# A change to a kernel

A Trainium2 kernel in Tile for eight cores. Each change is traced through the code before it is run; then its result is given, and at the end why.

## The inputs

From the reference program:

~~~python
kernel_name = 'mk_adaln_d1_jaxref_r2_58bae6'
_drawn_inputs = setup_float32
def setup_float32(seed: int=0):
    np.random.seed(seed)
    _w = jnp.asarray
    def _L0_attn_setup():
        import jax, jax.numpy as jnp
        import numpy as np
        B, T, D, H = (4, 512, 512, 16)
        key = jax.random.key(0)
        ks = jax.random.split(key, 7)
        x = jax.random.normal(ks[0], (B, T, D), dtype=jnp.float32)
        scale = 0.02
        Wq = jax.random.normal(ks[1], (D, D), dtype=jnp.float32) * scale
        Wk = jax.random.normal(ks[2], (D, D), dtype=jnp.float32) * scale
        Wv = jax.random.normal(ks[3], (D, D), dtype=jnp.float32) * scale
        bq = jax.random.normal(ks[4], (D,), dtype=jnp.float32) * scale
        bk = jax.random.normal(ks[5], (D,), dtype=jnp.float32) * scale
        bv = jax.random.normal(ks[6], (D,), dtype=jnp.float32) * scale
        temperature = jnp.ones((H, 1, 1), dtype=jnp.float32)
        return {'x': x, 'Wq': Wq, 'bq': bq, 'Wk': Wk, 'bk': bk, 'Wv': Wv, 'bv': bv, 'temperature': temperature}
    _L0_attn_in = _L0_attn_setup()
    def _L0_ffn_setup():
        import jax, jax.numpy as jnp
        import numpy as np
        CAPACITY_FACTOR = 0.5
        key = jax.random.key(0)
        ks = jax.random.split(key, 5)
        B, S, D, F = (4, 2048, 512, 2048)
        scale_in = 1.0 / np.sqrt(D)
        scale_ff = 1.0 / np.sqrt(F)
        return {'hidden_states': jax.random.normal(ks[0], (B, S, D), dtype=jnp.float32), 'w_router': jax.random.normal(ks[1], (D,), dtype=jnp.float32) * scale_in, 'W1': jax.random.normal(ks[2], (D, F), dtype=jnp.float32) * scale_in, 'b1': jnp.zeros((F,), dtype=jnp.float32), 'W2': jax.random.normal(ks[3], (F, D), dtype=jnp.float32) * scale_ff, 'b2': jnp.zeros((D,), dtype=jnp.float32)}
    _L0_ffn_in = _L0_ffn_setup()
    _L0_c = _w((lambda *s: np.random.randn(*s).astype(np.float32) * 0.05)(8, 512))
    _L0_wmod = _w((lambda *s: np.random.randn(*s).astype(np.float32) * 0.05)(512, 6 * 512) * 512 ** (-0.5))
    _d = {'L0_attn_x': _L0_attn_in['x'], 'L0_attn_Wq': _L0_attn_in['Wq'], 'L0_attn_bq': _L0_attn_in['bq'], 'L0_attn_Wk': _L0_attn_in['Wk'], 'L0_attn_bk': _L0_attn_in['bk'], 'L0_attn_Wv': _L0_attn_in['Wv'], 'L0_attn_bv': _L0_attn_in['bv'], 'L0_attn_temperature': _L0_attn_in['temperature'], 'L0_ffn_w_router': _L0_ffn_in['w_router'], 'L0_ffn_W1': _L0_ffn_in['W1'], 'L0_ffn_b1': _L0_ffn_in['b1'], 'L0_ffn_W2': _L0_ffn_in['W2'], 'L0_ffn_b2': _L0_ffn_in['b2'], 'L0_c': _L0_c, 'L0_wmod': _L0_wmod}
    _x0 = _d['L0_attn_x']
    _d['L0_attn_x'] = jax.random.normal(jax.random.fold_in(jax.random.key(0), 1), (8, 1024, 512), dtype=_x0.dtype)
    del _x0
    return _d
def setup_float32(seed=0):
    import zlib
    import numpy as np
    out = dict(_drawn_inputs(seed))
    spreads = {'L0_attn_temperature': (1.0, 0.6), 'L0_ffn_b1': (0.0, 0.8), 'L0_ffn_b2': (0.0, 0.711)}
    factors = {'L0_attn_Wq': 6.634,
     'L0_attn_bq': 8.0,
     'L0_attn_Wk': 7.442,
     'L0_attn_bk': 8.0,
     'L0_attn_Wv': 7.631,
     'L0_attn_bv': 8.0}
    for name, (base, spread) in spreads.items():
        noise = np.random.default_rng([zlib.crc32(name.encode()), seed]).standard_normal(out[name].shape)
        drawn = base * np.exp(spread * noise) if base else spread * noise
        out[name] = jnp.asarray(drawn.astype(out[name].dtype))
    for name, factor in factors.items():
        out[name] = (out[name] * factor).astype(out[name].dtype)
    return out
def setup_inputs():
    return {k: jnp.asarray(v).astype(jnp.bfloat16) for k, v in setup_float32(0).items()}
~~~

## The kernel

This version passes the check below.

~~~python
from concourse import mybir
import concourse.bass as bass
from concourse.mybir import AluOpType as Op, ActivationFunctionType as AF, AxisListType as AX, EngineType as ET
F32 = mybir.dt.float32
BF = mybir.dt.bfloat16
F16 = mybir.dt.float16
NB, H, DH, T, D, F = 8, 16, 32, 1024, 512, 2048
ALL8 = [list(range(8))]
def input_shard_spec():
    ax = ("core_a", "core_b", "hbm")
    return {
        "L0_attn_x": (None, ax, None),
        "L0_attn_temperature": (ax, None, None),
    }
def kernel(tc, ins, outs):
    with (
        tc.sbuf_pool(name="const", bufs=1) as cp,
        tc.sbuf_pool(name="b1", bufs=1) as b1,
        tc.sbuf_pool(name="b2", bufs=2) as b2,
        tc.sbuf_pool(name="b3", bufs=3) as b3,
        tc.sbuf_pool(name="b4", bufs=4) as b4,
        tc.sbuf_pool(name="b5", bufs=5) as b5,
        tc.sbuf_pool(name="ep", bufs=22) as ep,
        tc.sbuf_pool(name="st", bufs=8) as st,
        tc.psum_pool(name="ps", bufs=3) as ps,
        tc.psum_pool(name="pm", bufs=1) as pm,
        tc.tile_pool(name="dr", bufs=1, space=bass.MemoryType.DRAM) as dr,
        tc.tile_pool(name="dr2", bufs=2, space=bass.MemoryType.DRAM) as dr2,
    ):
        Body(tc, tc.nc, ins, outs[0], cp, b1, b2, b3, b4, b5, ep, st, ps, pm, dr, dr2).run()
class Thread:
    def __init__(self, gen):
        self.gen, self.tag, self.bank = gen, None, None
class Body:
    def __init__(self, tc, nc, ins, out, cp, b1, b2, b3, b4, b5, ep, st, ps, pm, dr, dr2):
        self.__dict__.update(locals())
        self.X = ins["L0_attn_x"]
    def free(self, kind):
        self.lock[kind] = None
    def advance(self, t):
        tag = next(t.gen, "end")
        if tag == "end":
            self.threads.remove(t)
        t.tag = tag
    def lights(self, slot=None):
        for t in list(self.threads):
            if t.tag == slot:
                self.advance(t)
    def pick(self, kind, only=None):
        for t in sorted(self.threads, key=lambda t: t.pri):
            if only not in (None, t):
                continue
            tag = (t.tag or "").rstrip("-")
            if tag in (kind, "any") and self.lock[kind] in (None, t):
                self.lock[kind] = t
                t.bank = kind
                cost = 0.3 if t.tag.endswith("-") else 1.0
                self.advance(t)
                return cost
        return 0
    def units(self, budget=2.0):
        budget -= self.pick("mf")
        budget -= self.pick("mp")
        while budget > 0:
            c = self.pick("mf", self.ft) or (self.pick("mp", self.ft) if self.extra else 0)
            if not c:
                return
            budget -= c
    def copy(self, out, in_):
        if self.burst:
            self.nc.vector.tensor_copy(out, in_)
        else:
            self.nc.scalar.activation(out, in_, AF.Copy)
    def spawn(self, gen, pri=1):
        t = Thread(gen)
        t.pri = pri
        self.threads.append(t)
        return t
    def bank(self, kind, dt=F32, shape=(128, 512)):
        return self.pm.tile(list(shape), dt, name=kind)
    def load_wmod(self, s):
        self.wmod[s] = []
        for k in range(0, 4, 2):
            t = self.ep.tile([128, 2, D], BF, name="e")
            self.nc.sync.dma_start(t[:], self.ins["L0_wmod"][k * 128:(k + 2) * 128, s * D:(s + 1) * D].rearrange("(k p) n -> p k n", p=128))
            self.wmod[s] += [t[:, 0, :], t[:, 1, :]]
    def setup(self):
        nc, cp, ins = self.nc, self.cp, self.ins
        sy = nc.sync
        cc = cp.tile([8, D], BF, name="cc")
        sy.dma_start(cc[:], ins["L0_c"][:, :])
        self.load_x(0)
        self.load_wmod(1)
        self.load_wmod(0)
        self.W = {}
        for n in ("Wk", "Wv", "Wq"):
            t = cp.tile([128, 4, D], BF, name=n)
            sy.dma_start(t[:], ins["L0_attn_" + n][:, :].rearrange("(k p) n -> p k n", p=128))
            self.W[n] = t
        self.bm = cp.tile([128, 5, D], BF, name="bm")
        nc.gpsimd.memset(self.bm[:], 0.0)
        for i, n in enumerate(("L0_attn_bv", "L0_ffn_b2", "L0_attn_bq", "L0_attn_bk")):
            sy.dma_start(self.bm[0:1, i, :], ins[n][:].unsqueeze(0))
        sy.dma_start(self.bm[0:1, 4, :], ins["L0_ffn_b1"][3 * D:4 * D].unsqueeze(0))
        self.load_x(1)
        for i in (2, 3, 4, 5):
            self.load_wmod(i)
        tb = cp.tile([128, 2], BF, name="tb")
        nc.scalar.dma_start(tb[:], ins["L0_attn_temperature"][:, :, :].rearrange("h a b -> (h a b)").partition_broadcast(128))
        bk = cp.tile([128, D], BF, name="bk")
        nc.scalar.dma_start(bk[:], ins["L0_attn_bk"][:].partition_broadcast(128))
        idf = self.idf = cp.tile([128, 128], F32, name="idf")
        nc.gpsimd.memset(idf[:], 0.0)
        nc.gpsimd.affine_select(out=idf[:], in_=idf[:], compare_op=Op.not_equal, fill=1.0, base=0,
                                pattern=[[-1, 128]], channel_multiplier=1)
        self.idb = cp.tile([32, 32], BF, name="idb")
        nc.vector.tensor_copy(self.idb[:], idf[0:32, 0:32])
        self.idh = cp.tile([128, 128], F16, name="idh")
        nc.vector.tensor_copy(self.idh[:], idf[:])
        self.mhalf = cp.tile([128, 1], F32, name="mhalf")
        nc.gpsimd.memset(self.mhalf[:], -0.5)
        self.ones_b = cp.tile([128, 128], BF, name="ones_b")
        nc.gpsimd.memset(self.ones_b[:], 1.0)
        self.ones_f = cp.tile([128, 128], F32, name="ones_f")
        nc.gpsimd.memset(self.ones_f[:], 1.0)
        self.tmp = cp.tile([128, 1], F32, name="tmp")
        for q in range(0, 128, 32):
            nc.gpsimd.tensor_copy(self.tmp[q:q + 32, :], tb[q:q + 32, (q // 32) % 2:(q // 32) % 2 + 1])
        self.bkt = cp.tile([128, D], F32, name="bkt")
        nc.gpsimd.tensor_scalar(self.bkt[:], bk[:], self.tmp[:], None, Op.mult)
        pt = self.bank("mf", BF, (128, 4, 8))
        for k in range(4):
            nc.tensor.transpose(pt[:, k, :], cc[:, k * 128:(k + 1) * 128], self.idb[0:8, 0:8])
        P0 = self.ps.tile([128, 2, 512], F32, name="S")
        warm = cp.tile([128, 512], BF, name="warm")
        nc.vector.memset(warm[:], 0.0)
        for _ in range(8):
            nc.tensor.matmul(P0[:, 0, :], warm[:, 0:128], warm[:], start=True, stop=True)
        th = cp.tile([128, 4, 8], F32, name="th")
        nc.scalar.activation(th[:], pt[:], AF.Tanh, scale=0.5)
        c32 = cp.tile([128, 4, 8], F32, name="c32")
        nc.vector.tensor_scalar(c32[:], pt[:], 0.5, None, Op.mult)
        sil = cp.tile([128, 4, 8], F32, name="sil")
        nc.vector.scalar_tensor_tensor(sil[:], th[:], 1.0, c32[:], Op.add, Op.mult)
        cT = self.cT = cp.tile([128, 4, 2, 8], F16, name="cT")
        nc.vector.tensor_copy(cT[:, :, 0, :], sil[:])
        nc.vector.tensor_tensor(cT[:, :, 1, :], sil[:], cT[:, :, 0, :], Op.subtract)
        mv, rs = self.stats(self.xt[0][:])
        xn = self.b1.tile([128, D], F32, name="xn")
        nc.vector.tensor_scalar(xn[:], self.xt[0][:], mv[:, 0:1], rs[:], Op.subtract, Op.mult)
        for s in (1, 0):
            self.mod_bcast(P0[:, s, :], 0, s)
        xm = self.b1.tile([128, D], F32, name="xm")
        nc.vector.scalar_tensor_tensor(xm[:], P0[:, 1, :], 1.0, xn[:], Op.add, Op.mult)
        h0 = self.b2.tile([128, D], F16, name="h16")
        nc.vector.tensor_tensor(h0[:], xm[:], P0[:, 0, :], Op.add)
        return h0
    def mod_bcast(self, p, b, s):
        for k in range(4):
            self.nc.tensor.matmul(p, self.cT[:, k, 0, b:b + 1].broadcast_to([128, 128]), self.wmod[s][k],
                                  start=(k == 0), stop=(k == 3))
    def setup2(self):
        nc, cp, ins = self.nc, self.cp, self.ins
        sy = nc.sync
        self.modd = self.dr.tile([8, 6 * D], F16, name="modd")
        brow = cp.tile([20, 128], BF, name="brow")
        todo = [2, 3, 1, 0, 4, 5]
        for i, s in enumerate(todo):
            p = None
            for v in ((0, 1) if s in (2, 5) else (0,)):
                yield "mf"
                if p is None:
                    p = self.bank("mf")
                for k in range(4):
                    nc.tensor.matmul(p[0:8, :], self.cT[:, k, v, :], self.wmod[s][k],
                                     start=(k == 0 and v == 0), stop=(k == 3 and (v == 1 or s not in (2, 5))))
            yield None
            r = self.b4.tile([8, D], F16, name="modr")
            if s in (1, 4):
                nc.vector.tensor_scalar(r[:], p[0:8, :], 1.0, None, Op.add)
            elif s in (2, 5):
                raw = self.b1.tile([8, D], F32, name="raw")
                ab = self.b1.tile([8, D], F32, name="mab")
                sg = self.b1.tile([8, D], F32, name="msg")
                nc.vector.tensor_copy(raw[:], p[0:8, :])
                nc.gpsimd.tensor_scalar(sg[:], raw[:], 0.0, -0.5, Op.is_ge, Op.add)
                nc.gpsimd.tensor_tensor(ab[:], raw[:], sg[:], Op.mult)
                nc.gpsimd.tensor_scalar(ab[:], ab[:], 4.0, 0.5, Op.mult, Op.max)
                nc.gpsimd.tensor_tensor(r[:], ab[:], sg[:], Op.mult)
            else:
                nc.vector.tensor_copy(r[:], p[0:8, :])
            self.free("mf")
            sy.dma_start(self.modd[:, s * D:(s + 1) * D], r[:])
            self.mod_ready.add(s)
            if i == 1:
                sy.dma_start(brow[0:16, :], ins["L0_ffn_b1"][:].rearrange("(f p) -> f p", p=128))
                sy.dma_start(brow[16:20, :], ins["L0_ffn_w_router"][:].rearrange("(f p) -> f p", p=128))
        yield "mf"
        p = self.bank("mf", BF, (128, 20))
        nc.tensor.transpose(p[:], brow[:], self.idb[0:20, 0:20])
        yield None
        self.bc = cp.tile([128, 20], BF, name="bc")
        nc.vector.tensor_copy(self.bc[:], p[:])
        self.free("mf")
        io = cp.tile([128, 8], F32, name="io")
        nc.gpsimd.iota(io[:], pattern=[[128, 8]], base=0, channel_multiplier=0, allow_small_or_imprecise_dtypes=True)
        self.tie = cp.tile([128, 128], F32, name="tie")
        nc.gpsimd.iota(self.tie[:], pattern=[[1, 2], [2, 64]], base=0, channel_multiplier=0,
                       allow_small_or_imprecise_dtypes=True)
        ioc = cp.tile([128, 1], F32, name="ioc")
        pid = nc.gpsimd.partition_id()
        nc.gpsimd.tensor_scalar(ioc[:], io[:, bass.ds(pid, 1)], 1.0, None, Op.mult)
        nc.gpsimd.tensor_scalar(self.tie[:], self.tie[:], ioc[:], -1e-7, Op.add, Op.mult)
        self.W1 = cp.tile([128, 4, F], BF, name="W1")
        self.W2 = cp.tile([128, 16, D], BF, name="W2")
        for k in range(4):
            yield None
            sy.dma_start(self.W1[:, k, :], ins["L0_ffn_W1"][k * 128:(k + 1) * 128, :])
        for k in range(0, 16, 4):
            yield None
            sy.dma_start(self.W2[:, k:k + 4, :], ins["L0_ffn_W2"][k * 128:(k + 4) * 128, :].rearrange("(k p) n -> p k n", p=128))
        self.w_ready = True
    def load_x(self, b):
        t = self.b4.tile([128, D], BF, name="xt")
        for a in range(2):
            self.nc.sync.dma_start(t[a * 64:(a + 1) * 64, :],
                                   self.X[b, :, :].rearrange("(q a) c -> a q c", a=2)[a])
        self.xt[b] = t
    def load_mod(self, b, part):
        lo, hi = ((0, 2), (2, 5), (5, 6))[part]
        t = (self.b5 if part == 2 else self.b2).tile([128, hi - lo, D], F16, name=f"mod{part}")
        self.nc.sync.dma_start(t[:], self.modd[b, lo * D:hi * D].rearrange("(s c) -> s c", c=D).partition_broadcast(128))
        return t
    def stats(self, src):
        nc, st = self.nc, self.st
        s6 = st.tile([128, 6], F32, name="s6")
        mv = st.tile([128, 2], F32, name="mv")
        rs = st.tile([128, 1], F32, name="rs")
        nc.vector.bn_stats(s6[:], src)
        nc.vector.bn_aggr(mv[:], s6[:])
        nc.gpsimd.tensor_scalar(rs[:], mv[:, 1:2], 1e-5, None, Op.add)
        nc.gpsimd.tensor_tensor(rs[:], rs[:], self.mhalf[:], Op.pow)
        return mv, rs
    def norm(self, src, mv, rs, scale, shift, pool, name, fast=False):
        nc = self.nc
        eng = nc.vector if fast or self.burst else nc.gpsimd
        xn = self.b1.tile([128, D], F32, name="xn")
        eng.tensor_scalar(xn[:], src, mv[:, 0:1], rs[:], Op.subtract, Op.mult)
        xm = self.b1.tile([128, D], F32, name="xm")
        eng.tensor_tensor(xm[:], xn[:], scale, Op.mult)
        h = pool.tile([128, D], F16, name=name)
        eng.tensor_tensor(h[:], xm[:], shift, Op.add)
        return h
    def transposes(self, h):
        p = self.bank("mp", F16, (128, 4, 128))
        for k in range(4):
            self.nc.tensor.transpose(p[:, k, :], h[:, k * 128:(k + 1) * 128], self.idh[:])
        return p
    def prologue(self, b, h=None):
        nc = self.nc
        if b == 1:
            xt = self.xt[1]
            mv, rs = self.stats(xt[:])
            xn = self.b1.tile([128, D], F32, name="xn")
            nc.vector.tensor_scalar(xn[:], xt[:], mv[:, 0:1], rs[:], Op.subtract, Op.mult)
            yield "mp"
            p = self.bank("mp")
            self.mod_bcast(p[:], 1, 1)
            yield None
            xm = self.b1.tile([128, D], F32, name="xm")
            nc.vector.scalar_tensor_tensor(xm[:], p[:], 1.0, xn[:], Op.add, Op.mult)
            self.free("mp")
            yield "mp"
            p = self.bank("mp")
            self.mod_bcast(p[:], 1, 0)
            yield None
            h = self.b2.tile([128, D], F16, name="h16")
            nc.vector.tensor_tensor(h[:], xm[:], p[:], Op.add)
            self.free("mp")
        elif b > 1:
            while not {0, 1} <= self.mod_ready:
                yield None
            xt = self.xt[b]
            m = self.load_mod(b, 0)
            yield "B"
            mv, rs = self.stats(xt[:])
            yield None
            while b in (5, 7) and not self.burst and self.pos in (4, 5, 6):
                yield None
            h = self.norm(xt[:], mv, rs, m[:, 1, :], m[:, 0, :], self.b2, "h16")
            for _ in range(2):
                yield None
        if b == 0:
            self.load_x(2)
            self.load_x(3)
        yield "mp-"
        p = self.transposes(h)
        yield None
        hT = self.b2.tile([128, 4, 128], F16, name="hT")
        self.copy(hT[:], p[:])
        self.free("mp")
        yield "mp"
        p = self.bank("mp")
        for k in range(4):
            nc.tensor.matmul(p[:], hT[:, k, :], self.W["Wk"][:, k, :], start=(k == 0), stop=(k == 3 and b == 0))
        if b > 0:
            nc.tensor.matmul(p[:], self.ones_b[:], self.bm[:, 3, :], start=False, stop=True)
        yield None
        K = self.b2.tile([128, D], F16, name="K")
        if b == 0:
            nc.vector.scalar_tensor_tensor(K[:], p[:], self.tmp[:], self.bkt[:], Op.mult, Op.add)
        elif self.burst:
            nc.vector.tensor_scalar(K[:], p[:], self.tmp[:], None, Op.mult)
        else:
            nc.scalar.activation(K[:], p[:], AF.Copy, scale=self.tmp[:])
        self.free("mp")
        K2 = self.b2.tile([128, D], F16, name="K2")
        if b == 0:
            p = self.ps.tile([128, 2, 512], F32, name="S")[:, 0, :]
            for k in range(4):
                for a in range(2):
                    nc.tensor.matmul(p[a * 64:a * 64 + 64, :], hT[:, k, 64 - a * 64:128 - a * 64], self.W["Wk"][:, k, :],
                                     start=(k == 0), stop=(k == 3), tile_position=(0, a * 64))
            nc.vector.scalar_tensor_tensor(K2[:], p, self.tmp[:], self.bkt[:], Op.mult, Op.add)
        else:
            nc.sync.dma_start(K2[64:128, :], K[0:64, :])
            nc.sync.dma_start(K2[0:64, :], K[64:128, :])
        yield "mp"
        p = self.bank("mp")
        for k in range(4):
            nc.tensor.matmul(p[:], hT[:, k, :], self.W["Wv"][:, k, :], start=(k == 0), stop=False)
        nc.tensor.matmul(p[:], self.ones_b[:], self.bm[:, 0, :], start=False, stop=True)
        yield None
        V = self.b2.tile([128, D], F16, name="V")
        self.copy(V[:], p[:])
        self.free("mp")
        self.blk[b] = dict(K=K, K2=K2, V=V)
        yield "mp"
        p = self.bank("mp", F32, (128, 4, 128))
        for j in range(4):
            for k in range(4):
                nc.tensor.matmul(p[:, j, :], self.W["Wq"][:, k, j * 128:(j + 1) * 128], hT[:, k, :],
                                 start=(k == 0), stop=False)
            nc.tensor.matmul(p[:, j, :], self.bm[:, 2, j * 128:(j + 1) * 128], self.ones_b[:],
                             start=False, stop=True)
        yield None
        qT = self.b2.tile([128, 4, 128], BF, name="qT")
        self.copy(qT[:], p[:])
        self.free("mp")
        self.blk[b]["qT"] = qT
    def s_mm(self, g):
        nc = self.nc
        b, i = divmod(g, 16)
        a, j, h = i // 8, (i // 2) % 4, i % 2
        B = self.blk[b]
        S = self.ps.tile([128, 2, 512], F32, name="S")
        for sh in range(2):
            src = B["K"] if sh == a else B["K2"]
            q = sh * 64 + h * 32
            nc.tensor.matmul(S[:, sh, :], src[q:q + 32, j * 128:(j + 1) * 128], B["V"][q:q + 32, :],
                             start=True, stop=True, tile_position=(q, 0))
        self.S[g] = S
    def s_max(self, g):
        m = self.st.tile([128, 1], F32, name="mx")
        self.nc.vector.tensor_reduce(m[:], self.S[g][:], AX.XY, Op.max, negate=True)
        self.mx[g] = m
    def s_exp(self, g):
        b, i = divmod(g, 16)
        if i == 0:
            self.Z[b] = self.b2.tile([128, 16], F32, name="Z")
            self.E[b] = []
        e = self.ep.tile([128, 2, 512], BF, name="e")
        self.nc.scalar.activation(e[:].rearrange("p a b -> p (a b)"), self.S[g][:].rearrange("p a b -> p (a b)"), AF.Exp,
                                  bias=self.mx[g][:], accum_out=self.Z[b][:, i:i + 1])
        self.E[b].append(e)
        del self.S[g], self.mx[g]
    def qz(self, b, eng):
        nc = self.nc
        rz = self.b2.tile([128, 16], F32, name="rz")
        nc.vector.reciprocal(rz[:], self.Z[b][:])
        qz = self.b2.tile([128, 2, 4, 2, 32], BF, name="qz")
        for a in range(2):
            for h in range(2):
                eng.tensor_tensor(
                    qz[:, a, :, h, :], self.blk[b]["qT"][:, :, a * 64 + h * 32:a * 64 + h * 32 + 32],
                    rz[:].rearrange("p (a j h) -> p a j h", a=2, j=4)[:, a, :, h].unsqueeze(2).broadcast_to([128, 4, 32]), Op.mult)
        return qz
    def pv(self, b, p, qz, a):
        for j in range(4):
            for h in range(2):
                for sh in range(2):
                    q = sh * 64 + h * 32
                    self.nc.tensor.matmul(p[q:q + 32, :], qz[:, a, j, h, :], self.E[b][a * 8 + j * 2 + h][:, sh, :],
                                          start=(a == 0 and j == 0), stop=(a == 1 and j == 3), tile_position=(0, q))
    def score_mm(self, p, h2T):
        for k in range(4):
            self.nc.tensor.matmul(p[:, 0:128], self.bc[:, 16 + k:17 + k].broadcast_to([128, 128]), h2T[:, k, :],
                                  start=(k == 0), stop=(k == 3))
    def score(self, p, direct=False):
        nc = self.nc
        st = self.b1.tile([128, 128], F32, name="sct")
        nc.vector.tensor_tensor(st[:], p[:, 0:128], self.tie[:], Op.add)
        sc = self.st.tile([128, 1], F32, name="sc")
        dg = self.b1.tile([128, 128], F32, name="dg")
        nc.vector.tensor_tensor_reduce(dg[:], st[:], self.idf[:], 1.0, 0.0, Op.mult, Op.add, sc[:])
        nsc = self.st.tile([128, 1], F32, name="nsc")
        if direct:
            nc.vector.tensor_scalar(nsc[:], sc[:], -1.0, None, Op.mult)
            rb = self.b1.tile([128, 8, 128], F32, name="rb")
            with self.tc.collective(replica_groups=ALL8, shared_outs=[rb[:]], sems=1) as cc:
                inc = cc.remote_dma_broadcast_einops(rb[:], st[:], remote_sem=cc.sems[0], repeat="R p f -> S p R f")
                cc.wait_inc(cc.sems[0], inc, acquire=[rb[:]])
            return sc, nsc, rb[:].rearrange("p r f -> p (r f)")
        rows = self.dr2.tile([1, 8, 128], F32, name="rows")
        with self.tc.collective(replica_groups=ALL8, shared_outs=[rows[:]], sems=1) as cc:
            inc = cc.remote_dma_broadcast_einops(rows[:], st[0:1, :], remote_sem=cc.sems[0], repeat="R p f -> S p R f")
            cc.wait_inc(cc.sems[0], inc, acquire=[rows[:]])
        nc.gpsimd.tensor_scalar(nsc[:], sc[:], -1.0, None, Op.mult)
        return sc, nsc, rows
    def load_rows(self, rows):
        rb = self.b1.tile([128, 8 * 128], F32, name="rb")
        self.nc.sync.dma_start(rb[:], rows[0, :, :].rearrange("r f -> (r f)").partition_broadcast(128))
        return rb[:]
    def sigma(self, sc):
        sig = self.st.tile([128, 1], F32, name="sig")
        self.nc.scalar.activation(sig[:], sc[:], AF.Tanh, scale=0.5)
        return sig
    def rank(self, rb, nsc):
        sm = self.st.tile([128, 1], F32, name="sm")
        self.nc.scalar.activation(rb, rb, AF.Sign, bias=nsc[:], accum_out=sm[:])
        return sm
    def coef(self, sm, sig):
        nc = self.nc
        ct = self.st.tile([128, 1], F32, name="ct")
        nc.vector.tensor_scalar(ct[:], sm[:], 0.0, 0.5, Op.is_lt, Op.mult)
        coef = self.st.tile([128, 1], F32, name="coef")
        nc.vector.scalar_tensor_tensor(coef[:], sig[:], 1.0, ct[:], Op.add, Op.mult)
        return coef
    def epilogue(self, b):
        nc = self.nc
        B = self.blk[b]
        qz = self.qz(b, nc.vector if b == 0 else nc.gpsimd)
        while len(self.mod_ready) < 6:
            yield None
        M = self.load_mod(b, 1)
        gb = self.load_mod(b, 2)[:, 0, :]
        yield None
        yield "mp"
        p = self.bank("mp")
        self.pv(b, p, qz, 0)
        yield "mp"
        self.pv(b, p, qz, 1)
        yield None
        t = self.b1.tile([128, D], F32, name="agt")
        nc.vector.tensor_tensor(t[:], p[:], M[:, 0, :], Op.mult)
        self.free("mp")
        x2 = self.b5.tile([128, D], F32, name="x2")
        nc.gpsimd.tensor_tensor(x2[:], t[:], self.xt[b][:], Op.add)
        yield "B"
        mv, rs = self.stats(x2[:])
        yield None
        if b + 4 < NB:
            self.load_x(b + 4)
        h = self.norm(x2[:], mv, rs, M[:, 2, :], M[:, 1, :], self.b5, "h2")
        yield None
        yield "mp-"
        p = self.transposes(h)
        yield None
        h2T = self.b3.tile([128, 4, 128], F16, name="h2T")
        self.copy(h2T[:], p[:])
        self.free("mp")
        B.update(h2T=h2T, h2=h, x2=x2, gb=gb)
        yield "mp-"
        p = self.bank("mp")
        self.score_mm(p, h2T)
        yield "B"
        sc, nsc, rows = self.score(p)
        self.free("mp")
        yield None
        sig = self.sigma(sc)
        yield None
        yield None
        rb = self.load_rows(rows)
        yield None
        yield None
        yield "B"
        sm = self.rank(rb, nsc)
        yield "B"
        B["coef"] = self.coef(sm, sig)
    def ff1_mm(self, p, h2T, u, bias=False):
        for f in range(4):
            for k in range(4):
                self.nc.tensor.matmul(p[:, f, :], self.W1[:, k, (u * 4 + f) * 128:(u * 4 + f + 1) * 128], h2T[:, k, :],
                                      start=(k == 0), stop=(k == 3 and not bias))
            if bias:
                self.nc.tensor.matmul(p[:, f, :], self.bm[:, 4, f * 128:f * 128 + 128], self.ones_b[:],
                                      start=False, stop=True)
    def ff1_add(self, g, p, u):
        self.nc.vector.tensor_tensor(g[:, u * 4:u * 4 + 4, :], p,
                                     self.bc[:, u * 4:u * 4 + 4].unsqueeze(2).broadcast_to([128, 4, 128]), Op.add)
    def ff2_mm(self, p, g, u):
        for f in range(u * 4, u * 4 + 4):
            self.nc.tensor.matmul(p[:], g[:, f, :], self.W2[:, f, :], start=(f == 0), stop=False)
        if u == 3:
            self.nc.tensor.matmul(p[:], self.ones_b[:], self.bm[:, 1, :], start=False, stop=True)
    def ff1(self, b):
        nc = self.nc
        while "h2T" not in self.blk[b]:
            yield None
        B = self.blk[b]
        g = B["g"] = self.b2.tile([128, 16, 128], F16, name="g")
        pend = []
        for u in range(4):
            yield "any" if not pend else ("mf" if pend[0][2] == "mp" else "mp")
            kind = self.ft.bank
            p = self.bank(kind, F32, (128, 4, 128))
            self.ff1_mm(p, B["h2T"], u, u == 3)
            pend.append((u, p, kind))
            if self.extra and len(pend) < 2 and u < 3:
                continue
            yield None
            for u_, p_, kind_ in pend:
                if u_ == 3:
                    nc.scalar.activation(g[:, 12:16, :], p_[:], AF.Copy)
                else:
                    self.ff1_add(g, p_[:], u_)
                self.free(kind_)
            pend = []
    def ff2(self, b):
        B = self.blk[b]
        for u in range(4):
            yield "mf"
            if u == 0:
                p = self.bank("mf")
            self.ff2_mm(p, B["g"], u)
        yield None
        while "coef" not in B:
            yield None
        self.send(b, self.combine(b, p, self.nc.gpsimd))
        self.free("mf")
    def combine(self, b, p, eng):
        nc = self.nc
        B = self.blk[b]
        w = self.b1.tile([128, D], F32, name="w")
        fin = self.b2.tile([128, D], BF, name="fin")
        w2 = self.b1.tile([128, D], F32, name="w2")
        nc.vector.scalar_tensor_tensor(w[:], p[:], B["coef"][:], B["h2"][:], Op.mult, Op.add)
        eng.tensor_tensor(w2[:], w[:], B["gb"], Op.mult)
        eng.tensor_tensor(fin[:], w2[:], B["x2"][:], Op.add)
        return fin
    def send(self, b, fin):
        ev = self.b2.tile([128, 8, D], BF, name="ev")
        with self.tc.collective(replica_groups=ALL8, shared_outs=[ev[:]], sems=1) as cc:
            inc = cc.remote_dma_broadcast_einops(ev[:], fin[:], remote_sem=cc.sems[0], repeat="R p f -> S p R f")
            cc.wait_inc(cc.sems[0], inc, acquire=[ev[:]])
        self.spawn(self.write(b, ev))
    def write(self, b, ev):
        for _ in range(4):
            yield None
        for a in range(2):
            self.nc.sync.dma_start(self.out[b, :, :].rearrange("(r q a) c -> a q r c", r=8, a=2)[a],
                                   ev[a * 64:(a + 1) * 64, :, :])
        yield None
    def finish(self, p, coef, gb, r):
        nc = self.nc
        C = D // 2
        w = self.b1.tile([128, 2, C], F32, name="w")
        fin = self.b2.tile([128, 2, C], BF, name="fin")
        ev = self.b2.tile([128, 2, 8, C], BF, name="ev")
        for c in range(2):
            cs = slice(c * C, (c + 1) * C)
            nc.vector.scalar_tensor_tensor(w[:, c, :], p[c], coef[:], gb[:, cs], Op.mult, Op.mult)
            nc.vector.tensor_tensor(fin[:, c, :], w[:, c, :], r[:, cs], Op.add)
        with self.tc.collective(replica_groups=ALL8, shared_outs=[ev[:]], sems=2) as cc:
            inc = [cc.remote_dma_broadcast_einops(ev[:, c, :, :], fin[:, c, :], remote_sem=cc.sems[c], repeat="R p f -> S p R f")
                   for c in range(2)]
            for c in range(2):
                cc.wait_inc(cc.sems[c], inc[c], acquire=[ev[:, c, :, :]])
        for c in range(2):
            for a in range(2):
                (nc.scalar if a else nc.sync).dma_start(
                    self.out[NB - 1, :, c * C:(c + 1) * C].rearrange("(r q a) c -> a q r c", r=8, a=2)[a],
                    ev[a * 64:(a + 1) * 64, c, :, :])
    def ffn(self):
        nc = self.nc
        while not self.w_ready:
            yield None
        for grp, pos in (((0, 1), 4), ((2, 3), 4), ((4, 5), 2)):
            for b in grp:
                while b not in self.blk:
                    yield None
                yield from self.ff1(b)
            while self.pos < pos:
                yield None
            yield "B"
            self.burst = True
            for b in grp:
                g = self.blk[b]["g"][:].rearrange("p f t -> p (f t)")
                nc.scalar.activation(g, g, AF.Gelu_apprx_tanh)
            for b in grp:
                yield from self.ff2(b)
                if b >= 4 and "g" not in self.blk[NB - 2] and (b == 5 or "h2T" in self.blk[NB - 2]):
                    yield from self.ff1(NB - 2)
    def tail(self):
        nc = self.nc
        gelu = AF.Gelu_apprx_tanh
        def bank():
            return self.ps.tile([128, 2, 512], F32, name="S")[:, 0, :]
        b6, b7 = NB - 2, NB - 1
        B6 = self.blk[b6]
        M = self.load_mod(b7, 1)
        gb = self.load_mod(b7, 2)[:, 0, :]
        self.lights()
        self.lights("B")
        while self.ft in self.threads or self.lock["mp"]:
            self.lights()
            self.lights("B")
            self.pick("mf")
            self.pick("mp")
        qz = self.qz(b7, nc.vector)
        p = self.bank("mp")
        self.pv(b7, p, qz, 0)
        self.pv(b7, p, qz, 1)
        g6 = B6["g"]
        for u in range(0, 4, 2):
            gs = g6[:, u * 4:u * 4 + 8, :]
            nc.scalar.activation(gs, gs, gelu)
        pf = self.bank("mf")
        for u in range(4):
            self.ff2_mm(pf, g6, u)
        t = self.b1.tile([128, D], F32, name="agt")
        nc.vector.tensor_tensor(t[:], p[:], M[:, 0, :], Op.mult)
        x2 = self.b5.tile([128, D], F32, name="x2")
        nc.vector.tensor_tensor(x2[:], t[:], self.xt[b7][:], Op.add)
        mv, rs = self.stats(x2[:])
        while "coef" not in B6:
            self.lights()
            self.lights("B")
        h = self.norm(x2[:], mv, rs, M[:, 2, :], M[:, 1, :], self.b5, "h2", True)
        fin6 = self.combine(b6, pf, nc.vector)
        pt = self.transposes(h)
        h2T = self.b3.tile([128, 4, 128], F16, name="h2T")
        nc.scalar.activation(h2T[:], pt[:], AF.Copy)
        self.lights()
        p = self.bank("mp")
        self.score_mm(p, h2T)
        P = [bank(), bank(), bank(), self.bank("mf")]
        P = [p_.rearrange("p (f t) -> p f t", f=4) if u < 3 else p_[:].rearrange("p (f t) -> p f t", f=4) for u, p_ in enumerate(P)]
        for u in range(4):
            self.ff1_mm(P[u], h2T, u)
        sc, nsc, rb = self.score(p, True)
        self.send(b6, fin6)
        sig = self.sigma(sc)
        g7 = self.b2.tile([128, 16, 128], F16, name="g")
        for u in range(4):
            self.ff1_add(g7, P[u], u)
            gs = g7[:, u * 4:u * 4 + 4, :]
            nc.scalar.activation(gs, gs, gelu)
            if u == 1:
                sm = self.rank(rb, nsc)
            if u == 2:
                coef = self.coef(sm, sig)
        C = D // 2
        p = [bank()[:, 0:C] for c in range(2)]
        for c in range(2):
            for f in range(16):
                nc.tensor.matmul(p[c], g7[:, f, :], self.W2[:, f, c * C:(c + 1) * C], start=(f == 0), stop=False)
            nc.tensor.matmul(p[c], self.ones_b[:], self.bm[:, 1, c * C:(c + 1) * C], start=False, stop=True)
        r1 = self.b1.tile([128, D], F32, name="agt")
        nc.vector.tensor_tensor(r1[:], h[:], gb, Op.mult)
        r = self.b1.tile([128, D], F32, name="xn")
        nc.vector.tensor_tensor(r[:], r1[:], x2[:], Op.add)
        while self.threads:
            self.lights()
            self.lights("B")
        self.finish(p, coef, gb, r)
    def run(self):
        self.blk, self.S, self.mx, self.Z, self.E, self.xt, self.wmod = {}, {}, {}, {}, {}, {}, {}
        self.threads, self.lock, self.extra = [], {"mp": None, "mf": None}, False
        self.burst, self.pos, self.ft = False, 0, Thread(iter(()))
        self.mod_ready, self.w_ready = set(), False
        with self.tc.manual_schedule(engines={ET.PE, ET.Activation, ET.DVE, ET.SP}):
            h0 = self.setup()
            self.spawn(self.prologue(0, h0))
            while True:
                self.lights()
                if 0 in self.blk:
                    break
                self.units(0.5)
            self.spawn(self.prologue(1))
            self.spawn(self.setup2(), 2)
            self.ft = self.spawn(self.ffn(), 3)
            self.main()
    def main(self):
        N = NB * 8
        self.s_mm(0)
        self.s_mm(1)
        self.s_max(0)
        self.s_exp(0)
        self.s_max(1)
        for k in range(N):
            b, i = divmod(k, 8)
            if i == 0 and b > 0:
                self.spawn(self.epilogue(b - 1), 0)
            if i == 4 and b + 2 < NB:
                self.spawn(self.prologue(b + 2))
            last = k == N - 1
            if not last:
                while (k + 1) // 8 not in self.blk:
                    self.lights()
                    self.lights("B")
                    self.units(1.0)
                self.s_mm(2 * k + 2)
                self.s_mm(2 * k + 3)
            self.s_exp(2 * k + 1)
            self.pos = i
            self.extra = b == NB - 1
            self.lights()
            self.burst = False
            self.units()
            if not last:
                self.s_max(2 * k + 2)
                self.s_exp(2 * k + 2)
                self.lights("B")
                self.s_max(2 * k + 3)
        self.tail()
~~~

## The check

Each version is built for the chip and then run in the instruction-level simulator with its race detector on. The run must end, and the outputs must be finite and agree with the reference within bounds. A version can fail by a data race, a semaphore race, a deadlock, NaN or inf, wrong values, a read of memory that it has not written, or a refusal by the build. The simulator fills memory that was never written with NaN and refuses most reads of bytes that still belong to an earlier tile. Tile gives a tile its slot at its first write; tiles of one tag take their slots in the order in which the code first writes them, while other ready work may be reordered; a deadlock over slots is found when the kernel is built.

## Change 1, to the kernel above

~~~diff
--- before.py
+++ after.py
@@ -1,6 +1,8 @@
 from concourse import mybir
 import concourse.bass as bass
 from concourse.mybir import AluOpType as Op, ActivationFunctionType as AF, AxisListType as AX, EngineType as ET
+from concourse.libnrt import ArmIdentity
+from concourse.kernels.custom_comms.operand import get_peer_info
 F32 = mybir.dt.float32
 BF = mybir.dt.bfloat16
 F16 = mybir.dt.float16
@@ -554,6 +556,21 @@
             inc = cc.remote_dma_broadcast_einops(ev[:], fin[:], remote_sem=cc.sems[0], repeat="R p f -> S p R f")
             cc.wait_inc(cc.sems[0], inc, acquire=[ev[:]])
         self.spawn(self.write(b, ev))
+    def to_root(self, ev, pieces):
+        PA = {ArmIdentity(k, n=128).logical: ArmIdentity(k, n=128).pa for k in range(128)}
+        with self.tc.collective(replica_groups=ALL8, shared_outs=[ev[:]], sems=len(pieces)) as cc:
+            for arm in self.tc.SwitchCoreId([ET.Pool], n=128):
+                r = arm.logical % 8
+                if r == 0:
+                    cc.wait_entry_barrier(synchronizes=[])
+                for sem, piece in zip(cc.sems, pieces):
+                    if r:
+                        to = get_peer_info(arm.pa, PA[arm.logical - r])
+                        cc.remote_dma(piece(r), piece(0), remote_sem=sem, pid=to.peer_pid, routing_id=to.peer_routing_id,
+                                      dma_engine_mask=to.peer_dma_mask)
+                    else:
+                        n = sum(get_peer_info(PA[arm.logical + k], arm.pa).peer_dma_mask.bit_count() for k in range(1, 8))
+                        cc.wait_inc(sem, n, acquire=[piece(k) for k in range(1, 8)])
     def write(self, b, ev):
         for _ in range(4):
             yield None
@@ -565,17 +582,12 @@
         nc = self.nc
         C = D // 2
         w = self.b1.tile([128, 2, C], F32, name="w")
-        fin = self.b2.tile([128, 2, C], BF, name="fin")
         ev = self.b2.tile([128, 2, 8, C], BF, name="ev")
         for c in range(2):
             cs = slice(c * C, (c + 1) * C)
             nc.vector.scalar_tensor_tensor(w[:, c, :], p[c], coef[:], gb[:, cs], Op.mult, Op.mult)
-            nc.vector.tensor_tensor(fin[:, c, :], w[:, c, :], r[:, cs], Op.add)
-        with self.tc.collective(replica_groups=ALL8, shared_outs=[ev[:]], sems=2) as cc:
-            inc = [cc.remote_dma_broadcast_einops(ev[:, c, :, :], fin[:, c, :], remote_sem=cc.sems[c], repeat="R p f -> S p R f")
-                   for c in range(2)]
-            for c in range(2):
-                cc.wait_inc(cc.sems[c], inc[c], acquire=[ev[:, c, :, :]])
+            nc.vector.tensor_tensor(ev[:, c, 0, :], w[:, c, :], r[:, cs], Op.add)
+        self.to_root(ev, [lambda r, c=c: ev[:, c, r, :] for c in range(2)])
         for c in range(2):
             for a in range(2):
                 (nc.scalar if a else nc.sync).dma_start(
~~~

### Trace

1. Hunks in the diff's order.
 - Imports: `ArmIdentity` and `get_peer_info` are added. No memory is touched.
 - `to_root(ev, pieces)` is new: one collective with `shared_outs=[ev[:]]` and two semaphores, a per-core switch on Pool, remote DMAs from `piece(0)` to `piece(r)`, and a wait on the root only.
 - `finish`: the `fin` tile ([128,2,256] BF, b2) is gone. DVE now writes its result to `ev[:, c, 0, :]`.
 - `finish`: the broadcast and its two `wait_inc` calls on every core are gone, and `self.to_root(...)` takes their place. The four output DMAs below are unchanged.

2. Shapes. `C` is 256. `ev` is [128,2,8,256] BF, which is 2*8*256*2 = 8192 bytes per partition, the size of `send`'s [128,8,512] BF tile under the same tag. `ev[:, c, 0, :]` is 128 partitions by 256 contiguous BF elements. DVE reads `w` and `r` in F32 and writes BF to SBUF, as it did into `fin`. The operand is legal and space does not grow. Closed.

3. Slots of tag `ev`, b2 with two slots. Sends of blocks 0 to 6 make seven tiles, on slots 0,1,0,1,0,1,0 if the slots alternate. The tile in `finish` is the eighth and takes the slot of block 5. Its first write is now the DVE add for c=0, where before it was inside the collective. Does that first write wait on something that follows it? The slot's last reader is `write(5, ev)`, two SP DMAs. Before `finish`, `while self.threads: self.lights(); self.lights("B")` drains every thread, so those DMAs stand earlier in SP order. The write of block 6 also stands there and uses the other slot. No cycle is visible.

4. Tag `fin`. The last `fin` is now block 6's, from `combine(b6, pf, nc.vector)`. Removing a later tile of a tag removes only a wait on a slot. Closed.

5. The sender's source. The DVE adds write `ev[:, 0, 0, :]` and `ev[:, 1, 0, :]` before `to_root` is traced, and core r sends `piece(0)` for c=0 and c=1. Those bytes are written, and the read goes through a tile access that the framework tracks. The lambda binds `c=c`, so the pieces are `ev[:, 0, r, :]` and `ev[:, 1, r, :]`, not c=1 twice. Closed.

6. Destinations. Core 1 writes root slot 1, core 4 writes slot 4 and core 7 writes slot 7. Each piece is 512 bytes per partition. On the root, slot 0 is local. The eight slots are disjoint, and the order r=0..7 matches `rearrange("(r q a) c -> a q r c", r=8, a=2)`. On the root the tile becomes complete.

7. Could a sender write into the root while the root's slot still holds block 5? Only the root calls `cc.wait_entry_barrier(synchronizes=[])`, and a sender goes straight to `cc.remote_dma`. In the earlier code no core called an explicit barrier before `remote_dma_broadcast_einops`, and that call also wrote into peers' reused slots. The explicit call on the one arm that never sends would fit a send that performs the barrier itself. The lines inside `remote_dma` are left out, so this remains possible but unproved.

8. Semaphore arithmetic. `for sem, piece in zip(cc.sems, pieces)` gives each half its own semaphore. The root waits for the sum over k=1..7 of `bit_count()` of the sender's mask. The sender computes its mask with `get_peer_info(arm.pa, PA[arm.logical - r])`, and the root with `get_peer_info(PA[arm.logical + k], arm.pa)`: the same source and destination pair, since arm.logical - r is the root of the group. The Trainium skill's page on DMA says that each participating engine's last descriptor posts a strongly ordered +1 after that engine's data. One increment per mask bit fits that, and the wait is for the full total. All seven contributions are needed, so no partial set meets it. The per-engine count of `remote_dma` itself is not printed.

9. Keys of `PA`: `range(128)` through `ArmIdentity(k, n=128).logical`. For arm 120, logical + 7 is 127. For arm 127, r is 7 and the root is 120. No key is missing if `logical` permutes 0..127.

10. What do cores 1 to 7 hold afterwards? On core 3, `ev[:, c, 0, :]` is written by its own DVE. `ev[:, c, 3, :]` as a destination of core 3's DMA is the root's memory, not core 3's. No core targets core 3: `to` is always `PA[arm.logical - r]`, the root. So on core 3 `ev[:, c, 1:8, :]` has no writer under this tile, for either c. The removed broadcast was what filled those seven slots on every core, and the removed `wait_inc` on every core went with it.

11. Does core 3 read them? The output DMAs are outside the switch:
 `self.out[NB - 1, :, c * C:(c + 1) * C]...` from `ev[a * 64:(a + 1) * 64, c, :, :]`.
 All eight cores run them and they cover slots 0..7. On core 3, c=0, a=0, the first such DMA reads 64 partitions of slots 1..7: 7*512 = 3584 bytes per partition that nobody wrote as this tile. These bytes last belonged to block 5's `ev` in the reused slot.

12. Could something else cover those bytes? `shared_outs=[ev[:]]` names the tile as a destination, and `acquire=[piece(k) for k in range(1, 8)]` claims the pieces, but that wait is reached only in the arm with r = 0. A name at trace time moves no data on core 3. If the simulator counted them as owned, the row order would still be wrong on core 3: slot 0 holds core 3's rows and is written out as r=0. If only core 0's output is compared and the other cores' reads go unchecked, the version would pass. No printed line says so, and the check's rule refuses most reads of an earlier tile's bytes.

13. Would the race detector fire first? The root's output DMAs follow its `wait_inc`. The non-root output DMAs and the remote DMA both read slot 0, and two reads do not conflict. No conflict appears besides the unproved entry in step 7.

14. Ranking. The read on seven of eight cores of `ev` slots 1..7 with no writer is met on every schedule, as soon as the first output DMA of the last block runs there. The possible early remote write of step 7 rests on lines not printed. The forecast is a refused read of another tile's bytes on a non-root core. The remaining doubt is whether the non-root copies are checked at all, since the design plainly gathers to core 0 alone.

Verdict before the run: it reads memory that it has not written, or goes out of bounds (chance of passing: 36 in 100).

### Result

The version read memory that it had not written, or went out of bounds.

~~~text
concourse.bass_interp.WorkerFailure: Worker process crashed during simulation: 2 (exit code 1), 3 (exit code 1), 4 (exit code 1), 5 (exit code 1), 6 (exit code 1), 7 (exit code 1), 8 (exit code 1)
Worker 2 raised RuntimeError: Attempt to read data for sbuf tensor ev_3419 (id: 638) accessed memory that's potentially conflicting with
- ev_3079 (line 554, id: 601)
~~~

## Why change 1 failed

Another version passed the same check. Against the failing version:

~~~diff
--- before.py
+++ after.py
@@ -556,10 +556,10 @@
             inc = cc.remote_dma_broadcast_einops(ev[:], fin[:], remote_sem=cc.sems[0], repeat="R p f -> S p R f")
             cc.wait_inc(cc.sems[0], inc, acquire=[ev[:]])
         self.spawn(self.write(b, ev))
-    def to_root(self, ev, pieces):
+    def to_root(self, ev, pieces, store):
         PA = {ArmIdentity(k, n=128).logical: ArmIdentity(k, n=128).pa for k in range(128)}
         with self.tc.collective(replica_groups=ALL8, shared_outs=[ev[:]], sems=len(pieces)) as cc:
-            for arm in self.tc.SwitchCoreId([ET.Pool], n=128):
+            for arm in self.tc.SwitchCoreId([ET.Pool, ET.SP, ET.Activation], n=128):
                 r = arm.logical % 8
                 if r == 0:
                     cc.wait_entry_barrier(synchronizes=[])
@@ -571,6 +571,8 @@
                     else:
                         n = sum(get_peer_info(PA[arm.logical + k], arm.pa).peer_dma_mask.bit_count() for k in range(1, 8))
                         cc.wait_inc(sem, n, acquire=[piece(k) for k in range(1, 8)])
+                if r == 0:
+                    store()
     def write(self, b, ev):
         for _ in range(4):
             yield None
@@ -587,12 +589,13 @@
             cs = slice(c * C, (c + 1) * C)
             nc.vector.scalar_tensor_tensor(w[:, c, :], p[c], coef[:], gb[:, cs], Op.mult, Op.mult)
             nc.vector.tensor_tensor(ev[:, c, 0, :], w[:, c, :], r[:, cs], Op.add)
-        self.to_root(ev, [lambda r, c=c: ev[:, c, r, :] for c in range(2)])
-        for c in range(2):
-            for a in range(2):
-                (nc.scalar if a else nc.sync).dma_start(
-                    self.out[NB - 1, :, c * C:(c + 1) * C].rearrange("(r q a) c -> a q r c", r=8, a=2)[a],
-                    ev[a * 64:(a + 1) * 64, c, :, :])
+        def store():
+            for c in range(2):
+                for a in range(2):
+                    (nc.scalar if a else nc.sync).dma_start(
+                        self.out[NB - 1, :, c * C:(c + 1) * C].rearrange("(r q a) c -> a q r c", r=8, a=2)[a],
+                        ev[a * 64:(a + 1) * 64, c, :, :])
+        self.to_root(ev, [lambda r, c=c: ev[:, c, r, :] for c in range(2)], store)
     def ffn(self):
         nc = self.nc
         while not self.w_ready:
~~~

On a core with `r` from 1 to 7, this `ev` gets only `ev[:, c, 0, :]`, from DVE. Its arm sends with `cc.remote_dma(piece(r), piece(0), ...)`, and `to` is always `PA[arm.logical - r]`, the root, so no core fills `ev[:, c, 1:8, :]` there. The four output DMAs stand outside the switch, so all eight cores read slots 0 to 7. Per half, seven slots of 512 bytes, 3584 bytes per partition, still belong to an earlier tile of tag `ev`.

The message names that pair, `ev_3419` read over `ev_3079`, and workers 2 to 8 failed, seven of eight; worker 1 is not listed, likely the root. `ev_3079` is likely block 5's tile from `send`, two tiles back in a pool of two. The deciding rule is the check's: most reads of bytes still belonging to an earlier tile are refused.

In the kernel before the change, the broadcast filled all eight slots on every core, and `wait_inc` acquired them there.

`if r == 0: store()` cures the read: only the root, whose arm acquires slots 1 to 7, stores. SP and Activation join the switch because `store` issues from them. On a chip the failing version's seven non-root cores would store stale rows to their `out`; whether anything uses those copies is not printed, not run.

The trace in hindsight. Steps 10 and 11 decided it: no writer for slots 1 to 7 on cores 1 to 7, then output DMAs that read them on all eight cores. The byte count 7*512 = 3584 and the eighth tile's slot both recount.

The result settles the doubt of steps 12 and 14: reads on the other cores are checked. The passing version never stores block 7 there, so its check does not need those copies.

Steps 7 and 8 rested on left-out lines of `remote_dma`. The early write asked about in step 7 is not reported; the passing version keeps the same barrier and sends, which settles nothing about a chip. That `ev_3079` is block 5's tile stays likely.

To carry over. When a broadcast to all cores becomes a gather to one root, check that every later read of the gathered tile that covers more than the slot a core writes itself moves into the root's arm, because the other cores no longer have a writer for the remaining slots.
